# A change to a kernel

A Trainium2 kernel in raw Bass. Each change is traced through the code before it is run; then its result is given, and at the end why.

## The inputs

From the reference program:

~~~python
kernel_name = 'mk_recurrent_d1_jaxref_r4_dbd21a'
_drawn_inputs = setup_inputs
def setup_inputs(seed: int=0):
    np.random.seed(seed)
    _w = jnp.asarray
    def _L0_attn_setup():
        import jax, jax.numpy as jnp
        import numpy as np
        K_FACTOR = 0.5
        key = jax.random.key(seed)
        k1, k2, k3, k4 = jax.random.split(key, 4)
        B, S, H, I = (1, 512, 1024, 2752)
        x = jax.random.normal(k1, (B, S, H), dtype=jnp.float32)
        w_gate = jax.random.normal(k2, (I, H), dtype=jnp.float32) * 0.02
        w_up = jax.random.normal(k3, (I, H), dtype=jnp.float32) * 0.02
        w_down = jax.random.normal(k4, (H, I), dtype=jnp.float32) * 0.02
        return {'x': x, 'w_gate': w_gate, 'w_up': w_up, 'w_down': w_down}
    _L0_attn_in = _L0_attn_setup()
    def _L0_ffn_setup():
        import jax, jax.numpy as jnp
        import numpy as np
        D = 1024
        F = 2752
        B, S = (4, 512)
        key = jax.random.key(seed)
        k_x, k_g, k_u, k_d = jax.random.split(key, 4)
        scale = 0.02
        return {'x': jax.random.normal(k_x, (B, S, D), dtype=jnp.float32), 'W_gate': jax.random.normal(k_g, (F, D), dtype=jnp.float32) * scale, 'W_up': jax.random.normal(k_u, (F, D), dtype=jnp.float32) * scale, 'W_down': jax.random.normal(k_d, (D, F), dtype=jnp.float32) * scale}
    _L0_ffn_in = _L0_ffn_setup()
    _d = {'L0_attn_x': _L0_attn_in['x'], 'L0_attn_w_gate': _L0_attn_in['w_gate'], 'L0_attn_w_up': _L0_attn_in['w_up'], 'L0_attn_w_down': _L0_attn_in['w_down'], 'L0_ffn_W_gate': _L0_ffn_in['W_gate'], 'L0_ffn_W_up': _L0_ffn_in['W_up'], 'L0_ffn_W_down': _L0_ffn_in['W_down']}
    _x0 = _d['L0_attn_x']
    _d['L0_attn_x'] = jax.random.normal(jax.random.fold_in(jax.random.key(seed), 1), (4, 512, 1024), dtype=_x0.dtype)
    del _x0
    return _d
def setup_inputs(seed=0):
    import zlib
    import numpy as np
    out = dict(_drawn_inputs(seed))
    spreads = {}
    factors = {}
    for name, (base, spread) in spreads.items():
        noise = np.random.default_rng([zlib.crc32(name.encode()), seed]).standard_normal(out[name].shape)
        drawn = base * np.exp(spread * noise) if base else spread * noise
        out[name] = jnp.asarray(drawn.astype(out[name].dtype))
    for name, factor in factors.items():
        out[name] = (out[name] * factor).astype(out[name].dtype)
    return out
~~~

## The kernel

This version passes the check below. Parts that the changes do not touch are left out, as marked.

~~~python
from contextlib import ExitStack
import concourse.bass as bass
from concourse import mybir
F32 = mybir.dt.float32
F32R = mybir.dt.float32r
U32 = mybir.dt.uint32
I16 = mybir.dt.int16
BF16 = mybir.dt.bfloat16
ALU = mybir.AluOpType
ACT = mybir.ActivationFunctionType
P = 128
TOKENS = 2048
H = 1024
I = 2752
K_ZERO = int(0.5 * I)
EPS = 1e-5
TB = 512
NB = TOKENS // TB
NT = TB // P
KC = H // P
SLAB = 512
NS = I // SLAB
REST = I - NS * SLAB
SLABS = NS + 1
NJ = -(-I // P)
TAIL = I - (NJ - 1) * P
RING = 4
AHEAD = RING - 1
A_TILES = NS * KC + KC // 2
B_TILES = 2 * NJ
TILES = A_TILES + B_TILES + 2 * NJ
TURNS = TILES // RING
REST0 = NS * KC
B0 = A_TILES
BD0 = B0 + B_TILES
AD0 = BD0 + NJ
ROUNDS = 31
DVE_ROWS = 2
ACT_ROWS = NT - DVE_ROWS
PAIRS = 4
GROUPS = NJ // PAIRS
ROUNDS_FIRST = 2
ROUNDS_GROUP = 5
ROUNDS_B = ROUNDS_FIRST + ROUNDS_GROUP * GROUPS
ROUNDS_AT = (0, 1, 3, 4)
CHECK_AT = 5
MASKS_AT = (7, 10, 13, 16)
EARLY = 9
LOOP4 = NJ // 4 - 1
OUT_POOL = 3
assert TILES % RING == 0 and B0 % RING == 0 and BD0 % RING == 0 and AD0 % RING == 2
assert 2 * TAIL == P and NJ == PAIRS * GROUPS + 2 and NJ == 4 * LOOP4 + 6
assert ROUNDS_B + len(ROUNDS_AT) == ROUNDS and len(MASKS_AT) == NT
assert 4 * REST * 4 <= 4 * H and I % 2 == 0 and TOKENS % TB == 0
def width(m):
    if REST0 <= m < B0:
        return 4 * REST
    return H // 2 if BD0 - 2 <= m < BD0 else H
def build(nc, x, w_a, w_rest, w_b, w_tail, wd_b, wd_a, out):
    x_v = x.rearrange("(b t p) h -> b p t h", t=NT, p=P)
    out_v = out.rearrange("(b t p) h -> b p t h", t=NT, p=P)
    split = nc.dram_tensor("split", (TILES, P, 2, H), F32, kind="Internal").ap()
    base = -(-nc.sbuf_base // 64) * 64
    with ExitStack() as ctx:
        place = [base]
        def at(name, words_shape, dt, offset):
            return nc.alloc_sbuf_tensor_at(name, [P, *words_shape], dt, offset=offset)
        def take(nbytes):
            got = place[0]
            place[0] += -(-nbytes // 32) * 32
            assert place[0] <= nc.sbuf_usable_end, place[0]
            return got
        def sem(name):
            return ctx.enter_context(nc.semaphore(name))
        xn_at = take(2 * KC * TB * 4)
        xnT = at("xnT", [2, KC, TB], F32R, xn_at)
        hid_ring = at("hid_ring", [RING, 2, TB], F32R, xn_at)
        key_buf = at("key_buf", [NJ * TB], F32, take(NJ * TB * 4))
        keys = key_buf[:, 0:NT * I].rearrange("p (t i) -> p t i", t=NT)
        key_bits = keys.bitcast(U32)
        hid_a = key_buf[:, :].rearrange("p (j n) -> p j n", j=NJ)
        prods = at("prods", [NT, I], F32, take(NT * I * 4))
        hid_buf = at("hid_buf", [NJ * TB], F32, take(NJ * TB * 4))
        hid_b = hid_buf[:, :].rearrange("p (j n) -> p j n", j=NJ)
        silu_g = hid_buf[:, 0:NT * H].rearrange("p (t h) -> p t h", t=NT)
        x_res = hid_buf[:, NT * H:2 * NT * H].rearrange("p (t h) -> p t h", t=NT)
        ring_at = take(RING * 2 * H * 4)
        w_split = [at(f"w_split{q}", [2, H], F32R, ring_at + q * 8 * H) for q in range(RING)]
        w_hi = [w_split[q][:, 0, :] for q in range(RING)]
        w_lo = [w_split[q][:, 1, :] for q in range(RING)]
        w_raw = [at(f"w_raw{q}", [H], F32, ring_at + q * 8 * H + 4 * H) for q in range(RING)]
        ranks = at("ranks", [I], I16, take(2 * I))
        signs = at("signs", [I], BF16, take(2 * I))
        ident = at("ident", [P], F32, take(4 * P))
        def small(name, shape, dt=F32):
            n = 4
            for s in shape:
                n *= s
            return at(name, shape, dt, take(n))
        stats = small("stats", [NT, 2, 6])
        mean_var = small("mean_var", [NT, 2])
# ... lines 102 to 105 left out
        bit = small("bit", [NT], U32)
        cand = small("cand", [NT], U32)
        accept = small("accept", [NT], U32)
        ones = small("ones", [NT], U32)
        counts = small("counts", [NT])
        limits = small("limits", [NT])
        sign_sum = small("sign_sum", [NT])
        need2 = small("need2", [1])
        found_f = found[:, :].bitcast(F32)
        cand_f = cand[:, :].bitcast(F32)
        ps = ctx.enter_context(nc.psum_tensor("ps", [P, 8, TB], F32))
        landed = [sem(f"landed{q}") for q in range(RING)]
        spilled = [sem(f"spilled{q}") for q in range(RING)]
        tiles_done = sem("tiles_done")
        hi_ready = sem("hi_ready")
        lo_ready = sem("lo_ready")
        x_landed = [sem(f"x_landed{t}") for t in range(NT)]
        xres_landed = sem("xres_landed")
        ln_step = sem("ln_step")
        xn_normed = sem("xn_normed")
        xn_turned = sem("xn_turned")
        xn_hi = sem("xn_hi")
        xn_ready = sem("xn_ready")
        a_mm = sem("a_mm")
        a_silu = sem("a_silu")
# ... lines 131 to 159 left out
        def columns(buf, j):
            return buf[:, j, :] if isinstance(j, int) else buf[:, bass.ds(j, 1), :].rearrange("p o n -> p (o n)")
        @block.sync
        def _(sp):
            sp.sem_inc(tiles_done, RING)
            sp.sem_inc(stored, 16)
            def raw_source(m):
                if m < REST0:
                    return w_a[m]
                if m < B0:
                    return w_rest[m - REST0]
                if m < BD0 - 2:
                    return w_b[m - B0]
                if m < BD0:
                    return w_tail[m - (BD0 - 2)]
                return wd_b[m - BD0] if m < AD0 else wd_a[m - AD0]
            def load_raw(m):
                q = m % RING
                sp.wait_ge(tiles_done, m + 1)
                if m >= RING:
                    sp.wait_ge(spilled[q], 16 * (m // RING))
                sp.dma_start(w_raw[q][:, 0:width(m)], raw_source(m)).then_inc(landed[q], 16)
            def spill(m):
                q, w = m % RING, width(m)
                sp.wait_ge(lo_ready, m + 1)
                sp.dma_start(split[m, :, :, 0:w], w_split[q][:, :, 0:w].bitcast(F32)).then_inc(spilled[q], 16)
            def load_split(b, m, i=None):
                q, w = m % RING, width(m)
                if i is None:
                    n, src = b * TILES + m, split[m]
                else:
                    n, src = b * TILES + i * RING + m, split[bass.ds(i * RING + m, 1)].rearrange("o p s n -> (o p) s n")
                sp.wait_ge(tiles_done, n + 1)
                sp.dma_start(w_split[q][:, :, 0:w].bitcast(F32), src[:, :, 0:w]).then_inc(landed[q], 16)
            def residual(b):
                sp.wait_ge(tiles_done, b * TILES + (AD0 + 2 + RING))
                sp.dma_start(x_res, x_v[bass.ds(b, 1)].rearrange("o p t h -> (o p) t h")).then_inc(xres_landed, 16)
            def next_x(b):
                for t in range(NT):
                    sp.dma_start(prods[:, t, 0:H], x_v[bass.ds(b, 1), :, t, :].rearrange("o p h -> (o p) h")).then_inc(x_landed[t], 16)
            def store(b):
                for t in range(NT):
                    if t < OUT_POOL:
                        sp.wait_ge(out_ready, b * OUT_POOL + (t + 1))
                    else:
                        sp.wait_ge(out_last, b * (NT - OUT_POOL) + (t - OUT_POOL + 1))
                    sp.dma_start(out_v[bass.ds(b, 1), :, t, :].rearrange("o p h -> (o p) h"), x_res[:, t, :]).then_inc(stored, 16)
            for t in range(NT):
                sp.dma_start(prods[:, t, 0:H], x_v[0][:, t, :]).then_inc(x_landed[t], 16)
            load_raw(0)
            load_raw(1)
            for m in range(2, TILES):
                load_raw(m)
                spill(m - 2)
                if m == AD0 + 5:
                    residual(0)
                    next_x(1)
            spill(TILES - 2)
            spill(TILES - 1)
            for q in range(RING):
                sp.wait_ge(spilled[q], 16 * TURNS)
            for q in range(AHEAD):
                load_split(1, q)
            store(0)
            def later(b, last):
                load_split(b, AHEAD)
                with sp.Fori(1, REST0 // RING) as i:
                    for q in range(RING):
                        load_split(b, q, i)
                for m in range(REST0, B0):
                    load_split(b, m)
                with sp.Fori(0, (BD0 - RING - B0) // RING) as i:
                    for q in range(RING):
                        load_split(b, B0 + q, i)
                for m in range(BD0 - RING, BD0):
                    load_split(b, m)
                with sp.Fori(0, (AD0 + 6 - BD0) // RING) as i:
                    for q in range(RING):
                        load_split(b, BD0 + q, i)
                residual(b)
                if not last:
                    next_x(b + 1)
                with sp.Fori(0, (TILES - AD0 - 6) // RING) as i:
                    for q in range(RING):
                        load_split(b, AD0 + 6 + q, i)
                if not last:
                    for q in range(AHEAD):
                        load_split(b + 1, q)
                store(b)
            with sp.Fori(1, NB - 1) as b:
                later(b, False)
            later(NB - 1, True)
            sp.wait_ge(stored, 16 * NT * NB + 16)
        @block.tensor
        def _(pe):
            def run(b, first_block):
                def weights(m, i=0):
                    if first_block:
                        pe.wait_ge(lo_ready, i * RING + (m + 1))
                    else:
                        pe.wait_ge(landed[m % RING], (b * TURNS + i + m // RING) * 16 + 16)
                def down_tile(t, q, s, first=False, last=False):
                    hi = hid_ring[:, s, 0, t * P:(t + 1) * P]
                    lo = hid_ring[:, s, 1, t * P:(t + 1) * P]
                    passes = ((hi, w_hi[q]), (hi, w_lo[q])) if last else ((hi, w_hi[q]), (hi, w_lo[q]), (lo, w_hi[q]))
                    for n, (h, w) in enumerate(passes):
                        for half in range(2):
                            ins = pe.matmul(ps[:, 2 * t + half, :], h, w[:, half * TB:(half + 1) * TB],
                                            start=(first and n == 0), stop=(last and n == 1))
                    return ins
                def down(m, hid_n, q, s, i=0, first=False, order=range(NT), bank_free=None):
                    weights(m, i)
                    pe.wait_ge(hid_lo, hid_n + 1)
                    for t in order:
                        for semaphore, value in bank_free(t) if bank_free else ():
                            pe.wait_ge(semaphore, value)
                        ins = down_tile(t, q, s, first)
                    ins.then_inc(tiles_done, 1)
                def down_last(m, hid_n, at, mm):
                    weights(m)
                    weights(m + 1)
                    pe.wait_ge(hid_lo, hid_n + 2)
                    for t in range(NT):
                        for j in (NJ - 2, NJ - 1):
                            ins = down_tile(t, (at + j) % RING, j % RING, last=(j == NJ - 1))
                            if t == NT - 1:
                                ins.then_inc(tiles_done, 1)
                        if t < NT - 1:
                            ins.then_inc(mm, 1)
                def down_rest(at, hid_at, mm):
                    for j in range(1, RING):
                        down(at + j, b * (2 * NJ) + hid_at + j, (at + j) % RING, j)
                    with pe.Fori(1, LOOP4) as i:
                        for r in range(RING):
                            down(at + r, b * (2 * NJ) + i * RING + (hid_at + r), (at + r) % RING, r, i)
                    for j in range(LOOP4 * RING, NJ - 2):
                        down(at + j, b * (2 * NJ) + hid_at + j, (at + j) % RING, j % RING)
                    down_last(at + (NJ - 2), b * (2 * NJ) + hid_at + (NJ - 2), at, mm)
                for k in range(KC):
                    if k % (KC // 2) == 0:
                        pe.wait_ge(xn_normed, b * (2 * NT) + (k // (KC // 2) + 1) * NT)
                    pe.wait_ge(ad_free, b * NT + (k // 2 + 1))
                    for t in range(NT):
                        ins = pe.transpose(ps[:, k, t * P:(t + 1) * P], prods[:, t, k * P:(k + 1) * P], ident[:, :])
                    ins.then_inc(xn_turned, 1)
                def a_products(k, q, gate, up, first_of_slab):
                    wide = gate.stop - gate.start
                    first, last = k == 0, k == KC - 1
                    for t in range(NT):
                        if first:
                            pe.wait_ge(a_free, first_of_slab + (t + 1))
                            pe.wait_ge(xn_ready, b * KC + (2 * t + 2))
                        hi = xnT[:, 0, k, t * P:(t + 1) * P]
                        lo = xnT[:, 1, k, t * P:(t + 1) * P]
# ... lines 314 to 322 left out
                with pe.Fori(0, NS) as s:
                    for k in range(KC):
                        weights(k, s * (KC // RING))
                        a_products(k, k % RING, slice(0, SLAB), slice(SLAB, 2 * SLAB),
                                   b * (SLABS * NT) + s * NT).then_inc(tiles_done, 1)
                for k in range(KC):
                    if k % 2 == 0:
# ... lines 330 to 333 left out
                    if k % 2 == 1:
                        ins.then_inc(tiles_done, 1)
                def b_tile(q, bank, chunks, first, last):
                    for n, k in enumerate(chunks):
                        hi = w_hi[q][:, n * P:(n + 1) * P]
                        lo = w_lo[q][:, n * P:(n + 1) * P]
                        pe.matmul(ps[:, bank, :], hi, xnT[:, 0, k, :], start=(first and n == 0), stop=False)
                        pe.matmul(ps[:, bank, :], hi, xnT[:, 1, k, :], start=False, stop=False)
                        ins = pe.matmul(ps[:, bank, :], lo, xnT[:, 0, k, :], start=False, stop=(last and k == KC - 1))
                    ins.then_inc(tiles_done, 1)
                def b_chunk(i, c, tail=False):
                    pe.wait_ge(b_free, b * NJ + i * PAIRS + (c + 1))
                    pe.wait_ge(a_free, b * (SLABS * NT) + (SLABS * NT + c + 1))
                    for u in range(2):
                        m = B0 + 2 * c + u
                        weights(m, i * 2)
                        if tail:
                            b_tile(m % RING, 2 * c, range(u * KC // 2, (u + 1) * KC // 2), u == 0, u == 1)
                        else:
                            b_tile(m % RING, 2 * c + u, range(KC), True, True)
                with pe.Fori(0, GROUPS) as i:
                    for c in range(PAIRS):
                        b_chunk(i, c)
                b_chunk(GROUPS, 0)
                b_chunk(GROUPS, 1, tail=True)
                def after_b(t):
                    last_in_pair = NJ - 2 + t if t < 2 else NJ - 6 + t
                    return [(b_free, b * NJ + (PAIRS + last_in_pair + 1))]
                down(BD0, b * (2 * NJ), BD0 % RING, 0, 0, True, (2, 3, 0, 1), after_b)
                down_rest(BD0, 0, bd_mm)
                pe.wait_ge(masked, b * NT + NT)
                for j in range(NJ):
                    if j < 8:
                        pe.wait_ge(g_ready, b * NT + (j // 2 + 1))
                    elif j < NJ - 1:
                        pe.wait_ge((ha_even, ha_odd)[j % 2], b * (NJ // 2) + (j - 8) // 2 + 1)
                    if j == NJ - 2:
                        pe.wait_ge(ha_odd, b * (NJ // 2) + (j - 7) // 2 + 1)
                    rows = P if j < NJ - 1 else TAIL
                    for t in range(NT):
                        ins = pe.transpose(ps[0:rows, j % 8, t * P:(t + 1) * P], prods[:, t, j * P:j * P + rows], ident[:, :])
                    ins.then_inc(turned, 1)
                def after_turn(t):
                    turns = (NJ - 1 - 2 * t) // 8 * 4 + t + 1
                    return [(ha_even, b * (NJ // 2) + turns), (ha_odd, b * (NJ // 2) + turns)]
                down(AD0, b * (2 * NJ) + NJ, AD0 % RING, 0, 0, True, (3, 0, 1, 2), after_turn)
                down_rest(AD0, NJ, ad_mm)
            pe.wait_ge(ident_ready, 2)
            run(0, True)
            with pe.Fori(1, NB) as b:
                run(b, False)
        @block.scalar
        def _(act):
            def run(b, first_block):
                def hi(m):
                    if first_block and m < TILES:
                        q, w = m % RING, width(m)
                        act.wait_ge(landed[q], m // RING * 16 + 16)
                        act.activation(w_hi[q][:, 0:w], w_raw[q][:, 0:w], ACT.Copy).then_inc(hi_ready, 1)
                def hid_split(dst, src, rows=P):
                    act.activation(hid_ring[0:rows, dst, 0, :], src[0:rows], ACT.Copy).then_inc(hid_hi, 1)
                def count(n):
                    act.wait_ge(cand_ready, b * (ROUNDS + 1) + n + 1)
                    for t in range(DVE_ROWS, NT):
                        if t > DVE_ROWS:
                            act.wait_ge(act_counted, b * (ROUNDS * ACT_ROWS) + n * ACT_ROWS + (t - DVE_ROWS))
                        act.activation(signs[:, :], keys[:, t, :], ACT.Sign, bias=cand_f[:, t:t + 1], scale=-1.0,
                                       accum_out=counts[:, t:t + 1]).then_inc(act_counted, 1)
                for k in range(KC):
                    act.wait_ge(xn_turned, b * KC + (k + 1))
                    act.activation(xnT[:, 0, k, :], ps[:, k, :], ACT.Copy).then_inc(xn_hi, 1)
                for q in range(AHEAD):
                    hi(q)
                def silu_a(s, t, wide, last_tile):
                    if t < NT - 1:
                        act.wait_ge(a_mm, b * (SLABS * (NT - 1)) + s * (NT - 1) + (t + 1))
                    else:
                        act.wait_ge(tiles_done, last_tile + 1 + RING)
                    act.activation(keys[:, t, bass.ds(s * SLAB, wide)], ps[:, 2 * t, 0:wide], ACT.Silu).then_inc(a_silu, 1)
                if first_block:
                    for m in range(AHEAD, B0 + AHEAD):
                        if m == B0 + AHEAD - 1:
                            for t in range(NT):
                                silu_a(NS, t, REST, B0 - 1)
                        elif m <= REST0 + AHEAD and m >= KC + AHEAD - 1 and (m - AHEAD + 1) % KC == 0:
                            for t in range(NT):
                                silu_a((m - AHEAD + 1) // KC - 1, t, SLAB, m - AHEAD)
                        hi(m)
                else:
                    with act.Fori(0, NS) as s:
                        for t in range(NT):
                            silu_a(s, t, SLAB, b * TILES + s * KC + (KC - 1))
                    for t in range(NT):
                        silu_a(NS, t, REST, b * TILES + (B0 - 1))
                act.wait_ge(stored, b * (16 * NT) + 16)
                def silu_b(i, c, rows=P, tiles=1):
                    act.wait_ge(tiles_done, b * TILES + i * (2 * PAIRS) + (B0 + 2 * c + tiles + RING))
                    act.activation(columns(hid_b, i * PAIRS + c)[0:rows], ps[0:rows, 2 * c, :], ACT.Silu).then_inc(b_silu, 1)
                def group(i):
                    for c in range(PAIRS):
                        if first_block:
                            hi(B0 + 2 * (i * PAIRS + c) + 3)
                        silu_b(i, c)
                        count(i * ROUNDS_GROUP + (ROUNDS_FIRST + c + c // 3))
                        if c == 2:
                            count(i * ROUNDS_GROUP + (ROUNDS_FIRST + c + 1))
                        if first_block:
                            hi(B0 + 2 * (i * PAIRS + c) + 4)
                for n in range(ROUNDS_FIRST):
                    count(n)
                if first_block:
                    for i in range(GROUPS):
                        group(i)
                else:
                    with act.Fori(0, GROUPS) as i:
                        group(i)
                hi(BD0 - 4 + 3)
                silu_b(GROUPS, 0)
                hi(BD0)
                for j in range(AHEAD):
                    if j == 0:
                        act.wait_ge(tiles_done, b * TILES + (BD0 - 1 + RING))
                        act.wait_ge(b_free, b * NJ + (PAIRS + AHEAD))
                    if j == 2:
                        hi(BD0 + 1)
                        silu_b(GROUPS, 1, TAIL, 2)
                    hid_split(j, hid_b[:, j, :])
                hi(BD0 + 2)
                for j in range(NJ):
                    if j < NJ - 1:
                        hi(BD0 + j + 3)
                    if j + AHEAD < NJ:
                        act.wait_ge(tiles_done, b * TILES + (BD0 + j + 1 + RING))
                        if j == 0:
                            act.wait_ge(b_free, b * NJ + (NJ + PAIRS))
                        hid_split((j + AHEAD) % RING, hid_b[:, j + AHEAD, :], P if j + AHEAD < NJ - 1 else TAIL)
                    if j in ROUNDS_AT:
                        count(ROUNDS_B + ROUNDS_AT.index(j))
# ... lines 472 to 478 left out
                for t in range(NT):
                    if t < NT - 1:
                        act.wait_ge(bd_mm, b * (NT - 1) + (t + 1))
                    else:
                        act.wait_ge(tiles_done, b * TILES + (AD0 + RING))
                    act.activation(silu_g[:, t, :], ps[:, 2 * t:2 * t + 2, :], ACT.Silu).then_inc(g_ready, 1)
                for j in range(1, NJ, 2):
                    act.wait_ge(turned, b * NJ + (j + 1))
                    rows = P if j < NJ - 1 else TAIL
                    act.activation(hid_a[0:rows, j, :], ps[0:rows, j % 8, :], ACT.Copy).then_inc(ha_odd, 1)
                    c = (j - EARLY) // 4
                    if j >= EARLY and (j - EARLY) % 4 == 0 and c < AHEAD:
                        act.wait_ge((ha_even, ha_odd)[c % 2], b * (NJ // 2) + (c // 2 + 1))
                        hid_split(c, hid_a[:, c, :])
                act.wait_ge(ha_even, b * (NJ // 2) + NJ // 2)
                act.wait_ge(ha_odd, b * (NJ // 2) + NJ // 2)
                hi(AD0 + AHEAD - 1)
                for j in range(NJ):
                    if j < NJ - 1:
                        hi(AD0 + j + AHEAD)
                    if j + AHEAD < NJ:
                        act.wait_ge(tiles_done, b * TILES + (AD0 + j + 1 + RING))
                        hid_split((j + AHEAD) % RING, hid_a[:, j + AHEAD, :], P if j + AHEAD < NJ - 1 else TAIL)
            act.wait_ge(consts, 1)
            act.activation(need2[:, :], need2[:, :], ACT.Silu)
            run(0, True)
            with act.Fori(1, NB) as b:
                run(b, False)
        @block.gpsimd
        def _(pool):
            pool.memset(ident[:, :], 0.0).then_inc(ident_ready, 1)
            pool.wait_ge(ident_ready, 1)
            pool.affine_select(out=ident[:, :], in_=ident[:, :], compare_op=ALU.not_equal, fill=1.0, base=0,
                               pattern=[[-1, P]], channel_multiplier=1).then_inc(ident_ready, 1)
            for m in range(TILES):
                q, w = m % RING, width(m)
                pool.wait_ge(hi_ready, m + 1)
                pool.tensor_tensor(w_lo[q][:, 0:w], w_raw[q][:, 0:w], w_hi[q][:, 0:w].bitcast(F32),
                                   ALU.subtract).then_inc(lo_ready, 1)
            with pool.Fori(0, NB) as b:
                pool.wait_ge(xres_landed, b * 16 + 16)
                for t in range(OUT_POOL):
                    pool.wait_ge(ad_free, b * NT + (NT + t + 1))
                    pool.tensor_tensor(x_res[:, t, :], x_res[:, t, :], silu_g[:, t, :], ALU.add).then_inc(out_ready, 1)
        @block.vector
        def _(dve):
            dve.memset(need2[:, :], 0.0).then_inc(consts, 1)
            dve.memset(ones[:, :], 1)
            dve.memset(limits[:, 0:DVE_ROWS], K_ZERO - 0.5)
            dve.memset(limits[:, DVE_ROWS:NT], 2 * K_ZERO - I - 0.5).then_inc(consts, 1)
            dve.sem_inc(a_free, NT)
            dve.sem_inc(b_free, PAIRS)
            dve.sem_inc(ad_free, NT)
            dve.sem_inc(signs_used, 1)
            dve.wait_ge(consts, 2)
            NORM_STEPS = 4 + 9
            def norm_stats(n, t):
                dve.wait_ge(x_landed[t], n * 16 + 16)
                for h in range(2):
                    ins = dve.bn_stats(stats[:, t, h, :], prods[:, t, h * TB:(h + 1) * TB])
                if t == NT - 1:
                    ins.then_inc(ln_step, 1)
# ... lines 541 to 543 left out
                def step(ins):
                    done[0] += 1
                    ins.then_inc(ln_step, 1)
                    dve.wait_ge(ln_step, n * NORM_STEPS + done[0])
# ... lines 548 to 561 left out
            def norm_apply(n):
                dve.wait_ge(ln_step, n * NORM_STEPS + NORM_STEPS)
                for half in (slice(0, H // 2), slice(H // 2, H)):
                    for t in range(NT):
                        dve.tensor_scalar(prods[:, t, half], prods[:, t, half], mean_var[:, t, 0:1], rstd[:, t:t + 1],
                                          ALU.subtract, ALU.mult).then_inc(xn_normed, 1)
            ROUND_STEPS = DVE_ROWS + 3
            CHECK_STEPS = ACT_ROWS + 2
            def run(b, last_block):
                def search_round(n):
                    dve.wait_ge(cand_ready, b * (ROUNDS + 1) + n + 1)
# ... lines 573 to 581 left out
                    dve.wait_ge(sel_step, done + (DVE_ROWS + 1))
                    dve.tensor_scalar(bit[:, :], bit[:, :], 1, None, ALU.logical_shift_right).then_inc(sel_step, 1)
                    dve.copy_predicated(found[:, :], accept[:, :], cand[:, :]).then_inc(sel_step, 1)
                    dve.wait_ge(sel_step, done + ROUND_STEPS)
                    dve.tensor_tensor(cand[:, :], found[:, :], bit[:, :], ALU.bitwise_or).then_inc(cand_ready, 1)
                def hid_lo_part(s, src, n, last=False):
                    dve.wait_ge(hid_hi, n + 1)
                    if last:
                        dve.tensor_tensor(hid_ring[TAIL:P, s, 0, :], src[0:TAIL], hid_ring[0:TAIL, s, 0, :].bitcast(F32),
                                          ALU.subtract).then_inc(hid_lo, 1)
                    else:
                        dve.tensor_tensor(hid_ring[:, s, 1, :], src, hid_ring[:, s, 0, :].bitcast(F32), ALU.subtract).then_inc(hid_lo, 1)
                for k in range(KC):
                    dve.wait_ge(xn_hi, b * KC + (k + 1))
                    dve.tensor_tensor(xnT[:, 1, k, :], ps[:, k, :], xnT[:, 0, k, :].bitcast(F32), ALU.subtract).then_inc(xn_ready, 1)
                def prod_keys(s, wide):
                    cols = bass.ds(s * SLAB, wide)
                    for t in range(NT):
                        dve.wait_ge(a_silu, b * (SLABS * NT) + s * NT + (t + 1))
                        dve.tensor_tensor(prods[:, t, cols], ps[:, 2 * t + 1, 0:wide], keys[:, t, cols], ALU.mult).then_inc(a_free, 1)
                    dve.wait_ge(a_free, b * (SLABS * NT) + s * NT + 2 * NT)
                    for t in range(NT):
                        dve.tensor_scalar(key_bits[:, t, cols], key_bits[:, t, cols], 0x7FFFFFFF, None, ALU.bitwise_and).then_inc(a_key, 1)
                with dve.Fori(0, NS) as s:
                    prod_keys(s, SLAB)
# ... lines 607 to 612 left out
                dve.memset(accept[:, :], 0).then_inc(cand_ready, 1)
                def product_b(i, c, tail=False):
                    dve.wait_ge(b_silu, b * NJ + i * PAIRS + (c + 1))
                    dve.wait_ge(tiles_done, b * TILES + i * (2 * PAIRS) + (B0 + 2 * c + 2 + RING))
                    chunk = columns(hid_b, i * PAIRS + c)
                    if tail:
                        dve.tensor_tensor(chunk[0:TAIL], ps[TAIL:P, 2 * c, :], chunk[0:TAIL], ALU.mult).then_inc(b_free, 1)
                    else:
                        dve.tensor_tensor(chunk, ps[:, 2 * c + 1, :], chunk, ALU.mult).then_inc(b_free, 1)
# ... lines 622 to 629 left out
                product_b(GROUPS, 0)
                dve.wait_ge(b_free, b * NJ + (NJ - 1 + PAIRS))
                for j in range(AHEAD):
                    if j == 2:
                        product_b(GROUPS, 1, tail=True)
                        dve.wait_ge(b_free, b * NJ + (NJ + PAIRS))
                    hid_lo_part(j, hid_b[:, j, :], b * (2 * NJ) + j)
                def check_found():
                    dve.tensor_tensor(cand[:, :], found[:, :], ones[:, :], ALU.add).then_inc(chk_step, 1)
                    dve.wait_ge(chk_step, b * CHECK_STEPS + 1)
                    for t in range(DVE_ROWS, NT):
                        dve.tensor_scalar(ranks[:, :], keys[:, t, :], cand_f[:, t:t + 1], 0.0, ALU.is_lt, ALU.add,
                                          accum_out=counts[:, t:t + 1]).then_inc(chk_step, 1)
                        dve.wait_ge(chk_step, b * CHECK_STEPS + (t - DVE_ROWS + 2))
                    dve.tensor_scalar(accept[:, DVE_ROWS:NT], counts[:, DVE_ROWS:NT], K_ZERO - 0.5, None, ALU.is_le).then_inc(chk_step, 1)
                    dve.wait_ge(chk_step, b * CHECK_STEPS + CHECK_STEPS)
                    dve.memset(bit[:, :], 0)
                    dve.copy_predicated(found[:, DVE_ROWS:NT], accept[:, DVE_ROWS:NT], cand[:, DVE_ROWS:NT]).then_inc(found_ready, 1)
                def mask(t):
# ... lines 649 to 651 left out
                    dve.wait_ge(signed, b * NT + (t + 1))
                    dve.tensor_scalar(ranks[:, :], signs[:, :], 0.0, None, ALU.is_equal).then_inc(tie_step, 1)
                    dve.wait_ge(tie_step, base + 1)
                    dve.tensor_tensor_scan(ranks[:, :], ranks[:, :], ranks[:, :], 0.0, ALU.add, ALU.add).then_inc(tie_step, 1)
# ... lines 656 to 659 left out
                    if 2 * K_ZERO != I:
                        raise NotImplementedError("another share of zeros")
                    dve.tensor_scalar(ranks[:, :], ranks[:, :], need2[:, :], None, ALU.is_gt).then_inc(tie_step, 1)
                    dve.wait_ge(tie_step, base + 4)
                    dve.tensor_tensor(ranks[:, :], ranks[:, :], signs[:, :], ALU.is_gt).then_inc(tie_step, 1)
# ... lines 665 to 697 left out
                for t in range(NT):
                    if t < NT - 1:
                        dve.wait_ge(ad_mm, b * (NT - 1) + (t + 1))
                    else:
                        dve.wait_ge(tiles_done, b * TILES + (TILES + RING))
                    dve.wait_ge(g_ready, b * NT + (t + 1))
                    dve.tensor_tensor(silu_g[:, t, :], ps[:, 2 * t:2 * t + 2, :], silu_g[:, t, :], ALU.mult).then_inc(ad_free, 1)
# ... lines 705 to 715 left out
def kernel(L0_attn_x, L0_attn_w_gate, L0_attn_w_up, L0_attn_w_down, L0_ffn_W_gate, L0_ffn_W_up, L0_ffn_W_down):
# ... lines 717 to 722 left out
    w_a = np.ascontiguousarray(np.concatenate(whole, axis=3)).reshape(REST0, P, 2 * SLAB)
# ... lines 724 to 727 left out
    w_b = np.ascontiguousarray(np.stack(whole, axis=1)).reshape(B_TILES - 2, P, H)
    tail = [w[(NJ - 1) * P:].reshape(TAIL, 2, KC // 2, P).transpose(1, 3, 2, 0) for w in gate_up]
    w_tail = np.ascontiguousarray(np.stack(tail, axis=3)).reshape(2, P, H // 2)
    def down(w):
        by_feature = np.asarray(w).T
        return np.ascontiguousarray(np.concatenate([by_feature, by_feature[-TAIL:]])).reshape(NJ, P, H)
# ... lines 734 to 736 left out
    args = [nc.dram_tensor(name, a.shape, mybir.dt.from_np(a.dtype), kind="ExternalInput").ap() for name, a in arrays.items()]
    out = nc.dram_tensor("out", (TOKENS, H), F32, kind="ExternalOutput").ap()
# ... lines 739 to 742 left out
~~~

## The check

Each version is built for the chip and then run in the instruction-level simulator with its race detector on. The run must end, and the outputs must be finite and agree with the reference within bounds. A version can fail by a data race, a semaphore race, a deadlock, NaN or inf, wrong values, a read of memory that it has not written, or a refusal by the build. The simulator fills memory that was never written with NaN and refuses most reads of bytes that still belong to an earlier tile. The race detector takes semaphore waits and drains, with what follows from them, as order. Queue order serves between TensorE's matmuls and transposes, except in the row-tile case below; on another engine it does not order a compute instruction's write after an earlier compute instruction's read, whatever the distance. It also counts as data races, when nothing orders them, two engines on one PSUM bank and 32-partition quadrant, reads included; two matmuls from different row tiles of one tiling mode into one bank and quadrant; and two Pool instructions in which different Q7 cores both read or both write the same 16 partitions, the cores being counted from each operand's start partition. A wait on an engine's compute instruction covers its earlier compute instructions. Most reads of SBUF or PSUM bytes last written under another tensor's name are refused, padding included.

## Change 1, to the kernel above

~~~diff
--- before.py
+++ after.py
@@ -59,7 +59,6 @@
 def build(nc, x, w_a, w_rest, w_b, w_tail, wd_b, wd_a, out):
     x_v = x.rearrange("(b t p) h -> b p t h", t=NT, p=P)
     out_v = out.rearrange("(b t p) h -> b p t h", t=NT, p=P)
-    split = nc.dram_tensor("split", (TILES, P, 2, H), F32, kind="Internal").ap()
     base = -(-nc.sbuf_base // 64) * 64
     with ExitStack() as ctx:
         place = [base]
@@ -115,7 +114,6 @@
         cand_f = cand[:, :].bitcast(F32)
         ps = ctx.enter_context(nc.psum_tensor("ps", [P, 8, TB], F32))
         landed = [sem(f"landed{q}") for q in range(RING)]
-        spilled = [sem(f"spilled{q}") for q in range(RING)]
         tiles_done = sem("tiles_done")
         hi_ready = sem("hi_ready")
         lo_ready = sem("lo_ready")
@@ -173,24 +171,12 @@
                 if m < BD0:
                     return w_tail[m - (BD0 - 2)]
                 return wd_b[m - BD0] if m < AD0 else wd_a[m - AD0]
-            def load_raw(m):
+            def load(b, m, src, i=0):
                 q = m % RING
-                sp.wait_ge(tiles_done, m + 1)
-                if m >= RING:
-                    sp.wait_ge(spilled[q], 16 * (m // RING))
-                sp.dma_start(w_raw[q][:, 0:width(m)], raw_source(m)).then_inc(landed[q], 16)
-            def spill(m):
-                q, w = m % RING, width(m)
-                sp.wait_ge(lo_ready, m + 1)
-                sp.dma_start(split[m, :, :, 0:w], w_split[q][:, :, 0:w].bitcast(F32)).then_inc(spilled[q], 16)
-            def load_split(b, m, i=None):
-                q, w = m % RING, width(m)
-                if i is None:
-                    n, src = b * TILES + m, split[m]
-                else:
-                    n, src = b * TILES + i * RING + m, split[bass.ds(i * RING + m, 1)].rearrange("o p s n -> (o p) s n")
-                sp.wait_ge(tiles_done, n + 1)
-                sp.dma_start(w_split[q][:, :, 0:w].bitcast(F32), src[:, :, 0:w]).then_inc(landed[q], 16)
+                sp.wait_ge(tiles_done, b * TILES + i * RING + (m + 1))
+                sp.dma_start(w_raw[q][:, 0:width(m)], src).then_inc(landed[q], 16)
+            def tile(src, at):
+                return src[bass.ds(at, 1)].rearrange("o p n -> (o p) n")
             def residual(b):
                 sp.wait_ge(tiles_done, b * TILES + (AD0 + 2 + RING))
                 sp.dma_start(x_res, x_v[bass.ds(b, 1)].rearrange("o p t h -> (o p) t h")).then_inc(xres_landed, 16)
@@ -206,58 +192,39 @@
                     sp.dma_start(out_v[bass.ds(b, 1), :, t, :].rearrange("o p h -> (o p) h"), x_res[:, t, :]).then_inc(stored, 16)
             for t in range(NT):
                 sp.dma_start(prods[:, t, 0:H], x_v[0][:, t, :]).then_inc(x_landed[t], 16)
-            load_raw(0)
-            load_raw(1)
-            for m in range(2, TILES):
-                load_raw(m)
-                spill(m - 2)
-                if m == AD0 + 5:
-                    residual(0)
-                    next_x(1)
-            spill(TILES - 2)
-            spill(TILES - 1)
-            for q in range(RING):
-                sp.wait_ge(spilled[q], 16 * TURNS)
             for q in range(AHEAD):
-                load_split(1, q)
-            store(0)
-            def later(b, last):
-                load_split(b, AHEAD)
+                load(0, q, raw_source(q))
+            with sp.Fori(0, NB) as b:
+                load(b, AHEAD, raw_source(AHEAD))
                 with sp.Fori(1, REST0 // RING) as i:
                     for q in range(RING):
-                        load_split(b, q, i)
+                        load(b, q, tile(w_a, i * RING + q), i)
                 for m in range(REST0, B0):
-                    load_split(b, m)
+                    load(b, m, raw_source(m))
                 with sp.Fori(0, (BD0 - RING - B0) // RING) as i:
                     for q in range(RING):
-                        load_split(b, B0 + q, i)
+                        load(b, B0 + q, tile(w_b, i * RING + q), i)
                 for m in range(BD0 - RING, BD0):
-                    load_split(b, m)
-                with sp.Fori(0, (AD0 + 6 - BD0) // RING) as i:
+                    load(b, m, raw_source(m))
+                with sp.Fori(0, NJ // RING) as i:
                     for q in range(RING):
-                        load_split(b, BD0 + q, i)
+                        load(b, BD0 + q, tile(wd_b, i * RING + q), i)
+                for m in range(AD0 - 2, AD0 + 6):
+                    load(b, m, raw_source(m))
                 residual(b)
-                if not last:
-                    next_x(b + 1)
+                next_x((b + 1) % NB)
                 with sp.Fori(0, (TILES - AD0 - 6) // RING) as i:
                     for q in range(RING):
-                        load_split(b, AD0 + 6 + q, i)
-                if not last:
-                    for q in range(AHEAD):
-                        load_split(b + 1, q)
+                        load(b, AD0 + 6 + q, tile(wd_a, i * RING + (6 + q)), i)
+                for q in range(AHEAD):
+                    load(b + 1, q, raw_source(q))
                 store(b)
-            with sp.Fori(1, NB - 1) as b:
-                later(b, False)
-            later(NB - 1, True)
             sp.wait_ge(stored, 16 * NT * NB + 16)
         @block.tensor
         def _(pe):
-            def run(b, first_block):
+            def run(b):
                 def weights(m, i=0):
-                    if first_block:
-                        pe.wait_ge(lo_ready, i * RING + (m + 1))
-                    else:
-                        pe.wait_ge(landed[m % RING], (b * TURNS + i + m // RING) * 16 + 16)
+                    pe.wait_ge(lo_ready, b * TILES + i * RING + (m + 1))
                 def down_tile(t, q, s, first=False, last=False):
                     hi = hid_ring[:, s, 0, t * P:(t + 1) * P]
                     lo = hid_ring[:, s, 1, t * P:(t + 1) * P]
@@ -379,16 +346,15 @@
                 down(AD0, b * (2 * NJ) + NJ, AD0 % RING, 0, 0, True, (3, 0, 1, 2), after_turn)
                 down_rest(AD0, NJ, ad_mm)
             pe.wait_ge(ident_ready, 2)
-            run(0, True)
-            with pe.Fori(1, NB) as b:
-                run(b, False)
+            with pe.Fori(0, NB) as b:
+                run(b)
         @block.scalar
         def _(act):
-            def run(b, first_block):
-                def hi(m):
-                    if first_block and m < TILES:
+            def run(b):
+                def hi(m, i=0):
+                    if m < TILES:
                         q, w = m % RING, width(m)
-                        act.wait_ge(landed[q], m // RING * 16 + 16)
+                        act.wait_ge(landed[q], (b * TURNS + i + m // RING) * 16 + 16)
                         act.activation(w_hi[q][:, 0:w], w_raw[q][:, 0:w], ACT.Copy).then_inc(hi_ready, 1)
                 def hid_split(dst, src, rows=P):
                     act.activation(hid_ring[0:rows, dst, 0, :], src[0:rows], ACT.Copy).then_inc(hid_hi, 1)
@@ -410,43 +376,37 @@
                     else:
                         act.wait_ge(tiles_done, last_tile + 1 + RING)
                     act.activation(keys[:, t, bass.ds(s * SLAB, wide)], ps[:, 2 * t, 0:wide], ACT.Silu).then_inc(a_silu, 1)
-                if first_block:
-                    for m in range(AHEAD, B0 + AHEAD):
-                        if m == B0 + AHEAD - 1:
+                with act.Fori(0, NS - 1) as s:
+                    for k in range(AHEAD, KC + AHEAD):
+                        if k == KC + AHEAD - 1:
                             for t in range(NT):
-                                silu_a(NS, t, REST, B0 - 1)
-                        elif m <= REST0 + AHEAD and m >= KC + AHEAD - 1 and (m - AHEAD + 1) % KC == 0:
-                            for t in range(NT):
-                                silu_a((m - AHEAD + 1) // KC - 1, t, SLAB, m - AHEAD)
-                        hi(m)
-                else:
-                    with act.Fori(0, NS) as s:
+                                silu_a(s, t, SLAB, b * TILES + s * KC + (KC - 1))
+                        hi(k, s * (KC // RING))
+                for m in range(REST0 - KC + AHEAD, B0 + AHEAD):
+                    if m == REST0 + AHEAD - 1:
                         for t in range(NT):
-                            silu_a(s, t, SLAB, b * TILES + s * KC + (KC - 1))
-                    for t in range(NT):
-                        silu_a(NS, t, REST, b * TILES + (B0 - 1))
+                            silu_a(NS - 1, t, SLAB, b * TILES + (REST0 - 1))
+                    if m == B0 + AHEAD - 1:
+                        for t in range(NT):
+                            silu_a(NS, t, REST, b * TILES + (B0 - 1))
+                    hi(m)
                 act.wait_ge(stored, b * (16 * NT) + 16)
                 def silu_b(i, c, rows=P, tiles=1):
                     act.wait_ge(tiles_done, b * TILES + i * (2 * PAIRS) + (B0 + 2 * c + tiles + RING))
                     act.activation(columns(hid_b, i * PAIRS + c)[0:rows], ps[0:rows, 2 * c, :], ACT.Silu).then_inc(b_silu, 1)
                 def group(i):
                     for c in range(PAIRS):
-                        if first_block:
-                            hi(B0 + 2 * (i * PAIRS + c) + 3)
+                        hi(*((B0 + 2 * (i * PAIRS + c) + 3,) if isinstance(i, int) else (B0 + 2 * c + 3, i * (2 * PAIRS // RING))))
                         silu_b(i, c)
                         count(i * ROUNDS_GROUP + (ROUNDS_FIRST + c + c // 3))
                         if c == 2:
                             count(i * ROUNDS_GROUP + (ROUNDS_FIRST + c + 1))
-                        if first_block:
-                            hi(B0 + 2 * (i * PAIRS + c) + 4)
+                        hi(*((B0 + 2 * (i * PAIRS + c) + 4,) if isinstance(i, int) else (B0 + 2 * c + 4, i * (2 * PAIRS // RING))))
                 for n in range(ROUNDS_FIRST):
                     count(n)
-                if first_block:
-                    for i in range(GROUPS):
-                        group(i)
-                else:
-                    with act.Fori(0, GROUPS) as i:
-                        group(i)
+                with act.Fori(0, GROUPS - 1) as i:
+                    group(i)
+                group(GROUPS - 1)
                 hi(BD0 - 4 + 3)
                 silu_b(GROUPS, 0)
                 hi(BD0)
@@ -501,21 +461,27 @@
                         hid_split((j + AHEAD) % RING, hid_a[:, j + AHEAD, :], P if j + AHEAD < NJ - 1 else TAIL)
             act.wait_ge(consts, 1)
             act.activation(need2[:, :], need2[:, :], ACT.Silu)
-            run(0, True)
-            with act.Fori(1, NB) as b:
-                run(b, False)
+            with act.Fori(0, NB) as b:
+                run(b)
         @block.gpsimd
         def _(pool):
             pool.memset(ident[:, :], 0.0).then_inc(ident_ready, 1)
             pool.wait_ge(ident_ready, 1)
             pool.affine_select(out=ident[:, :], in_=ident[:, :], compare_op=ALU.not_equal, fill=1.0, base=0,
                                pattern=[[-1, P]], channel_multiplier=1).then_inc(ident_ready, 1)
-            for m in range(TILES):
+            def lo(b, m, i=0):
                 q, w = m % RING, width(m)
-                pool.wait_ge(hi_ready, m + 1)
+                pool.wait_ge(hi_ready, b * TILES + i * RING + (m + 1))
                 pool.tensor_tensor(w_lo[q][:, 0:w], w_raw[q][:, 0:w], w_hi[q][:, 0:w].bitcast(F32),
                                    ALU.subtract).then_inc(lo_ready, 1)
             with pool.Fori(0, NB) as b:
+                for first, end in ((0, REST0), (B0, BD0 - RING), (BD0, TILES)):
+                    with pool.Fori(0, (end - first) // RING) as i:
+                        for q in range(RING):
+                            lo(b, first + q, i)
+                    if end < TILES:
+                        for m in range(end, end + RING):
+                            lo(b, m)
                 pool.wait_ge(xres_landed, b * 16 + 16)
                 for t in range(OUT_POOL):
                     pool.wait_ge(ad_free, b * NT + (NT + t + 1))
~~~

### Trace

1. The hunks, in order.
- The DRAM tensor `split` is removed.
- The semaphores `spilled[q]` are removed.
- `load_raw`, `spill` and `load_split` become `load` (raw weights into `w_raw[q]`, wait on `tiles_done`, increment `landed[q]`), with a helper `tile`.
- The SP program becomes one `Fori(0, NB)`, with `next_x((b + 1) % NB)` and `load(b + 1, q, ...)` also in the last block.
- PE `weights` always waits on `lo_ready`, offset by `b * TILES`; one loop over all blocks.
- ACT `hi` runs in every block and waits on `landed[q]` with `b * TURNS + i`; the slab loop and `group` are re-rolled.
- Pool `lo` moves inside the block loop and waits on `hi_ready` with `b * TILES`.

2. Constants. NS = 5, REST = 192, KC = 8, NJ = 22, REST0 = 40, B0 = 44, BD0 = 88, AD0 = 110, TILES = 132, TURNS = 33, GROUPS = 5. Widths: 768 for tiles 40..43, 512 for 86 and 87, otherwise 1024. `tiles_done` starts at 4 and ends at 4 + 528 = 532.

3. Does SP load every tile once, in order and in bounds? The prologue loads 0..2, then the loop loads 3.
- `Fori(1, 10)`: tiles 4..39 from `w_a[4..39]`, of 40 entries.
- Static 40..43 from `w_rest`.
- Ten trips: tiles 44..83 from `w_b[0..39]`, of 42 entries.
- Static 84, 85 (`w_b[40]`, `w_b[41]`) and 86, 87 (`w_tail`, width 512).
- Five trips: tiles 88..107 from `wd_b[0..19]`.
- Static 108..115: `wd_b[20]`, `wd_b[21]`, `wd_a[0..5]`.
- Four trips: tiles 116..131 from `wd_a[6..21]`.

Every looped tile has width 1024, equal to `width(m)` of its static `m`. The list is complete.

4. Is a slot overwritten while still read? `load` waits for `tiles_done >= n + 1`, n being the global tile number. With the initial 4, this means tile n−4, the previous user of slot q, has finished on PE: n = 4 needs 5, n = 200 needs 201. PE read that tile after `lo_ready`, which follows Pool's reads of `w_raw` and `w_hi`, which follow ACT's read. The removed `spilled` wait in `load_raw` protected only the spill's own read. The removed `lo_ready` wait on SP guarded only the spill.

5. Does ACT issue `hi` once per tile, in order? Pool counts `hi_ready`, so a gap would be fatal.
- `hi(0..2)`, then s = 0..3 with k = 3..10 give tiles 8s + k = 3..34. The slot is k % 4 and the turn is 2s + k // 4 = (8s + k) // 4. For s = 3, k = 10 that is tile 34, slot 2, turn 8.
- `range(35, 47)` gives 35..46, static, so 40..43 get width 768.
- `group(i)` gives 47 + 8i + 2c and 48 + 8i + 2c. The looped i = 0..3 cover 47..78 with turn offset 2i. The static `group(4)` covers 79..86, so tile 86 gets width 512.
- Then `hi(87)`, 88, 89, 90, 91..111 (j = 0..20), `hi(AD0 + AHEAD - 1)` = 112 and 113..131; larger m are skipped.

That makes 132 per block. Lines 472 to 478 are left out; the printed calls already cover every tile.

6. The `landed` values. Each slot receives 33 loads per block. Block 1, tile 0 waits for 33·16 + 16 = 544, the 34th DMA on slot 0. The 35th is held by `tiles_done` until PE has used the 34th, which follows this wait. The Trainium skill, "DMA: Bandwidth & Descriptors", warns that two DMAs in flight on one semaphore can fill each other's count. Here only one is ever in flight per slot, so each wait can be met in only one way.

7. Placement of `silu_a`. The loop puts slab s before `hi(8s + 10)`, slab 4 before `hi(42)` and slab 5 before `hi(46)`. For t = 3 the wait is `b * TILES + 8s + 7 + 1 + 4`, that is tile 8s + 7 done, whose `hi` was issued earlier. The following `hi(8s + 10)` needs a load that waits only for tile 8s + 6. No cycle forms here.

8. Pool. The ranges give 0..39 looped, 40..43 static, 44..83 looped, 84..87 static and 88..131 in eleven trips. Narrow tiles occur only in the static parts. Each `lo` waits for `hi_ready >= n + 1`. Operands are SBUF only and start at partition 0, so each core keeps its own partitions. Consecutive `lo` calls use different slots, and reuse of a slot is ordered by the chain of step 4. The neighbouring `x_res` adds touch `hid_buf` only.

9. Names. The DMA writes `w_raw[q][:, 0:w]`, and ACT and Pool read it under that name. ACT writes `w_hi` and Pool writes `w_lo`, both under `w_split`, before PE reads them. All four use the same w. The PE read widths for the rest tiles are in left-out lines; the printed `b_tile` tail reads 4·128 = 512 columns.

10. PE waits. `weights(k, 2s)` gives `b·132 + 8s + k + 1`, `weights(m, 2i)` gives `8i + m + 1`, and the down loop gives `4i + at + r + 1`. Each is the global tile number plus one, which matches Pool's count. The last wait is 528, which Pool reaches.

11. Block boundary: can it deadlock? Pool finishes `lo(b, 131)`, then waits for `ad_free >= 4b + 5..7`. These come from DVE after `ad_mm`, which needs only block b's `lo`. `store(b)` needs `out_ready` and `out_last` of block b (the `out_last` increment is in left-out lines). `load(b + 1, 3)` comes after `store(b)`. ACT's `hi(0..2)` of block b+1 follow the `xnT` copies, and those need PE transposes that wait on `xn_normed` and `ad_free`, with no weight tile involved. Pool then proceeds to `lo(b + 1, 0)`. `act.wait_ge(stored, 64b + 16)` needs stores already issued before `load(b, 3)`. Every wait points backwards.

12. Extra transfers in block 3.
- `next_x(0)` writes `prods[:, t, 0:H]` after `residual`'s wait for `tiles_done >= 396 + 116`, that is tile 111 done. PE's transposes of `prods` precede tile 110, and they followed `masked`, so the printed readers and writers are ordered before the write. The index (3 + 1) % 4 = 0 is in bounds.
- `load(4, 0..2)` waits for 529..531, all below 532, so `store(3)` is reached. Tile 130 increments at t = 3, after its last read of slot 2.
- No printed line waits for these seven DMAs, and no printed line touches their destinations afterwards. On transfers unwaited at kernel end the Trainium skill does not say. Whether the builder lowers `%` on a loop value is not in the printed lines.

13. Forecast. Tile order, widths, source indices and semaphore counts agree across SP, ACT, Pool and PE, and the split values are recomputed identically in each block. The riskiest new access is the raw DMA over `w_lo` bytes in later blocks, closed by `sp.wait_ge(tiles_done, b * TILES + i * RING + (m + 1))`. Next comes the surplus `next_x`, closed by the wait in `residual`. The remaining doubt lies in the builder's handling of the new loop expressions and in the unwaited tail DMAs, neither of which shows as a fault. The version is expected to pass.

Verdict before the run: it passes the check (chance of passing: 73 in 100).

### Result

The version passed the check. It also gave the right result on a Trainium2 chip.

## Why change 1 passed

A near version read memory that it had not written, or went out of bounds:

~~~text
RuntimeError: Attempt to read data for sbuf tensor w_raw2_60 (id: 17) accessed memory that's potentially conflicting with
  - w_split2_56 (line 66, 
~~~

From that version to this one:

~~~diff
--- before.py
+++ after.py
@@ -397,14 +397,15 @@
                 def group(i):
                     for c in range(PAIRS):
-                        hi(B0 + 2 * c + 3, i * (2 * PAIRS // RING))
+                        hi(*((B0 + 2 * (i * PAIRS + c) + 3,) if isinstance(i, int) else (B0 + 2 * c + 3, i * (2 * PAIRS // RING))))
                         silu_b(i, c)
                         count(i * ROUNDS_GROUP + (ROUNDS_FIRST + c + c // 3))
                         if c == 2:
                             count(i * ROUNDS_GROUP + (ROUNDS_FIRST + c + 1))
-                        hi(B0 + 2 * c + 4, i * (2 * PAIRS // RING))
+                        hi(*((B0 + 2 * (i * PAIRS + c) + 4,) if isinstance(i, int) else (B0 + 2 * c + 4, i * (2 * PAIRS // RING))))
                 for n in range(ROUNDS_FIRST):
                     count(n)
-                with act.Fori(0, GROUPS) as i:
+                with act.Fori(0, GROUPS - 1) as i:
                     group(i)
+                group(GROUPS - 1)
                 hi(BD0 - 4 + 3)
                 silu_b(GROUPS, 0)
~~~

The tightest spot is the width in `hi`. `q, w = m % RING, width(m)` is fixed at build time from the static `m`, while the tile actually handled is m + 8i.

The near version looped all five groups. At i = 4, c = 3, `hi(B0 + 2 * c + 4, ...)` has m = 54, so slot 2 and width 1024. The tile is 54 + 32 = 86, the first `w_tail` tile, and `load` writes only `w_raw[2][:, 0:512]`. `w_raw[q]` overlays `w_lo[q]`, so columns 512..1023 were last written by Pool for tile 82 under `w_split2`. That matches the pair of tensors in the message, `w_raw2_60` and `w_split2_56`. The message names no instruction, but only `hi` and `lo` read `w_raw[2]`, and Pool's `lo` handles tile 86 in its static part at width 512. The reader of those columns is therefore ACT's Copy.

The deciding rule is the check's: most reads of SBUF or PSUM bytes last written under another tensor's name are refused, this Copy's among them.

`act.Fori(0, GROUPS - 1)` followed by `group(GROUPS - 1)` makes tiles 79..86 static, so tile 86 is copied at width 512. The looped tiles 47..78 are all 1024 wide. The original kernel was protected the same way, by `for i in range(GROUPS): group(i)` in the first block.

The near version on a chip: not run. The surplus columns would likely go unused, since the tail `b_tile` reads 4·128 = 512 columns.

The trace in hindsight. Step 5 decided it: "The static `group(4)` covers 79..86, so tile 86 gets width 512", backed by step 9's check that DMA, ACT and Pool use one w. Step 13 ranked the raw DMA over `w_lo` as the riskiest access and listed widths only among the things that agree, not among the risks, although the width match is where the near version broke.

Parts of steps 5, 9, 11 and 12 rested on left-out lines: the omitted ACT lines, the PE widths of the rest tiles, the `out_last` increment, and later uses of `prods`.

The pass and the chip run settle both open doubts for this kernel: `(b + 1) % NB` on a loop value builds, and the seven unwaited tail DMAs raised no fault.

To carry over. When a static loop over tiles is rolled into a `Fori`, list the tile that each trip really handles and check that every build-time value taken from the static index (width, slot) still equals the value used by the load of that tile. Peel the trips that contain a tile of another width, above all where the buffer is overlaid by a tensor of another name.
